# A change to a kernel

A Trainium2 kernel in raw Bass. Each change is traced through the code before it is run; then its result is given, and at the end why.

## The inputs

From the reference program:

~~~python
kernel_name = 'mk_adaln_d1_jaxref_r8_5b7c06'
~~~

The reference program's inputs, by name, type and shape:

~~~text
L0_attn_u: float32 [32, 256, 128]
L0_attn_pre_norm_w: float32 [128]
L0_attn_in_proj_w: float32 [384, 128]
L0_attn_short_w: float32 [384, 1, 3]
L0_attn_short_b: float32 [384]
L0_attn_log_poles: float32 [128, 16, 1]
L0_attn_residues: float32 [128, 16]
L0_attn_D_skip: float32 [128]
L0_attn_out_proj_w: float32 [128, 128]
L0_attn_post_norm_w: float32 [128]
L0_attn_l1_w: float32 [336, 128]
L0_attn_l2_w: float32 [336, 128]
L0_attn_l3_w: float32 [128, 336]
L0_ffn_gate_w: float32 [2, 128]
L0_ffn_w1: float32 [2, 128, 512]
L0_ffn_b1: float32 [2, 512]
L0_ffn_w2: float32 [2, 512, 128]
L0_ffn_b2: float32 [2, 128]
L0_ffn_sw1: float32 [128, 512]
L0_ffn_sb1: float32 [512]
L0_ffn_sw2: float32 [512, 128]
L0_ffn_sb2: float32 [128]
L0_c: float32 [32, 128]
L0_wmod: float32 [128, 768]
~~~

## The kernel

This version passes the check below. Parts that the changes do not touch are left out, as marked.

~~~python
from contextlib import ExitStack
import concourse.bass as bass
from concourse import mybir
F32 = mybir.dt.float32
F32R = mybir.dt.float32r
BF16 = mybir.dt.bfloat16
ALU = mybir.AluOpType
ACT = mybir.ActivationFunctionType
ds = bass.ds
P = 128
LN_EPS = 1e-5
RMS_EPS = 1e-6
TILES = 4
GT = TILES * P
def pack_columns(widths):
    at, out = 0, {}
    for name, w in widths:
        out[name] = (at, at + w)
        at += w
    return out, at
def setup_columns(batch, poles, length):
    return pack_columns([("cT", batch), ("residues", poles), ("log_poles", poles), ("d_skip", 1),
                         ("short_w", 9), ("short_b", 3), ("pre_w", 1), ("post_w", 1), ("gate", 2),
                         ("ident", P), ("time", length)])
def weight_columns(hidden):
    return pack_columns([("out", P), ("down", 3 * hidden), ("up_b", 3 * hidden // P)])
def split_columns(ff, hidden):
    return pack_columns([("l1", ff), ("l2", ff), ("up", 3 * hidden), ("gate", P)])
def adaln_block(nc, x, setup, wmod, win, weights, raw, l3w, rows, out, batch, length, poles, ff, hidden):
    TOK = batch * length
    NG = TOK // GT
    NT = TOK // P
    SEQ = GT // length
    FFC = 3
    FW = ff // FFC
    UP = 3 * hidden // P
    CG = 8
    NCG = P // CG
    PARTS = 3
    REG = PARTS * CG * NT
    HW = 3 * P
    SLOTS = 4
# ... lines 43 to 46 left out
    raw_w = split_w - P
    MOD = 7
    with ExitStack() as ctx:
        def sb(name, shape, dt=F32):
            return ctx.enter_context(nc.sbuf_tensor(name, shape, dt))
        def sem(name):
            return ctx.enter_context(nc.semaphore(name))
        bank = [ctx.enter_context(nc.psum_tensor(f"bank{i}", [P, 512], F32)) for i in range(8)]
        filt_dram = nc.dram_tensor("filter_parts", [P, PARTS * HW], BF16)
        mod_dram = nc.dram_tensor("modulation", [batch, MOD * P], F32)
# ... lines 57 to 60 left out
        w_lo = sb("w_lo", [P, split_w], F32R)
        res = sb("res", [P, TOK])
        x2T = sb("x2T", [P, TOK])
        xv = sb("xv", [P, NCG * REG], BF16)
        y_all = xv[:, :].bitcast(F32)
# ... lines 66 to 72 left out
        gate_diff = sb("gate_diff", [P, 1])
        with ExitStack() as early:
            def sb1(name, width, dt=F32):
                return early.enter_context(nc.sbuf_tensor(name, [P, width], dt))
# ... lines 77 to 83 left out
        hid = sb("hid", [P, UP * GT])
        mlp = sb("mlp", [FW, FFC * GT])
        yx, y2, yc, xin, ffo, cent2 = (sb(n, [P, GT]) for n in ("yx", "y2", "yc", "xin", "ffo", "cent2"))
        znorm = hn2 = yx
        zT, h2T, h2T1, h2T0 = ([sb(f"{n}_{h}", [P, GT], F32R) for h in ("hi", "lo")] for n in ("zT", "h2T", "h2T1", "h2T0"))
        mod3 = sb("mod3", [P, SEQ * 4 * P])
        modg = sb("modg", [P, SEQ * P])
        junk2 = sb("junk2", [P, GT], BF16)
        def C(name):
            return cst[:, sc[name][0]:sc[name][1]]
        def W(name):
            return w_sb[:, wc[name][0]:wc[name][1]]
        ident = C("ident")
        decay = [y_all[:, i * length:(i + 1) * length] for i in range(4)]
        filt = y_all[:, 4 * length:5 * length]
        filt_r = y_all[:, 5 * length:6 * length]
        filt_p = xv[:, 14 * length:14 * length + PARTS * HW]
        mod_at = 16 * length
        mod_sb = y_all[0:batch, mod_at:mod_at + MOD * P]
        bias2 = y_all[0:batch, mod_at + MOD * P:mod_at + (MOD + 3) * P]
        sign = y_all[0:batch, mod_at + (MOD + 3) * P:mod_at + (MOD + 5) * P]
        taps_row = y_all[:, mod_at + (MOD + 5) * P:mod_at + (MOD + 11) * P]
        win_sb = y_all[:, mod_at + (MOD + 11) * P:mod_at + (MOD + 14) * P]
        time = y_all[:, mod_at + (MOD + 14) * P:mod_at + (MOD + 14) * P + length]
        raw_sb = x2T[:, TOK - raw_w:TOK]
        wmod_sb = x2T[:, TOK - raw_w - 6 * P:TOK - raw_w]
        names = """setup_in time_in wmod_in win_in raw_in w_in x_in0 x_in1 rows_in mod_out filt_out silu mod_mm mod_a mod_b mod_c mod_ready
        half_set decay_done filt_acc filt_d filt_1 filt_2 filt_3 filt_ready win_scaled w_hi_s w_lo_s gate_set
        mod1_in bn1 mvar1 veps1 rstd1_s cent_s h_s sumsq1_s meps1 rms1_s hnorm_s trh hT_s z_s zx2_s acc_s x2_s tap1 conv_s
        xvT_s trx xv1_s rest_s xv2_s rest_free
        conv_mm y_act y_dve
        yc_s trY yx_s up_mm up_act up_dve outp y2_s sumsq2 meps2 rms2 znorm_s trZ zT_hi zT_lo l3_mm xu_g xu_s ag_s xn_s
        bn2 mvar2 veps2 rstd2_s cent2_s h2_s trH h2T_hi h2T_lo router x1_s x0_s down_mm down_free addb fin
        xin_in mod3_in modg_in stored""".split()
        S = {n: sem(n) for n in names}
        toep_in = [sem(f"toep_in{i}") for i in range(SLOTS)]
        passed = {str(e.engine): sem(f"passed{i}") for i, e in enumerate((nc.scalar, nc.vector, nc.gpsimd))}
        block = ctx.enter_context(nc.Block())
        x_tok = x.rearrange("(t p) c -> p t c", p=P)
        xin3 = xin[:, :].rearrange("p (t c) -> p t c", c=P)
        out_tok = out.rearrange("(t p) c -> p t c", p=P)
        res3 = res[:, :].rearrange("p (t c) -> p t c", c=P)
        def hold(engine, name, value):
            engine.wait_ge(S[name], value)
            engine.sem_inc(passed[str(engine.engine)], 1)
        def tok(s, j):
            return res[:, ds(s * GT + j * P, P)]
        def group(s):
            return res[:, ds(s * GT, GT)]
        def by_channel(ap):
            return ap.rearrange("p (j g c) -> p g c j", j=TILES, c=CG)
        def packed(ap):
            return ap.rearrange("p (g c j) -> p g c j", j=TILES, c=CG)
        def xv_part(n, s):
            v = xv[:, :].rearrange("p (g q) -> p g q", q=REG)[:, :, n * CG * NT:(n + 1) * CG * NT]
            return v.rearrange("p g (c t) -> p g c t", t=NT)[:, :, :, ds(s * TILES, TILES)]
        def y_group(s):
            v = y_all.rearrange("p (g q) -> p g q", q=REG // 2)[:, :, 0:CG * NT]
            return v.rearrange("p g (c t) -> p g c t", t=NT)[:, :, :, ds(s * TILES, TILES)]
        def mod_rows(first, count, s):
            v = mod_dram.ap()[ds(s * SEQ, SEQ), first * P:(first + count) * P]
            return bass.AP(tensor=v.tensor, offset=v.offset, ap=[[0, P]] + [list(d) for d in v.ap])
        def mod_tile(t, row, rows, b):
            at = (b * rows + row) * P
            return t[:, at:at + P]
        def per_sequence(t, row, rows):
            v = t[:, :].rearrange("p (b r c) -> p b r c", b=SEQ, r=rows)[:, :, row:row + 1, :]
            return v.to_broadcast([P, SEQ, TILES // SEQ, P])
        def tiles(ap):
            return ap.rearrange("p (b q c) -> p b q c", b=SEQ, c=P)
        P1_LAG = 4
        def phase1(engine, step):
            for s in range(P1_LAG):
                step(s, s % 2)
            with engine.Fori(P1_LAG // 2, NG // 2) as h:
                step(h * 2, 0, True)
                step(h * 2 + 1, 1, True)
            for s in range(NG, NG + P1_LAG):
                step(s, s % 2)
        def z_bank(n, odd_step, lag):
            return bank[(1, 5)[(odd_step + lag) % 2] + n]
        def has(s, g_lag, loop):
            return loop or 0 <= s - g_lag < NG
        def phase3(engine, step):
            step(0, True, False)
            with engine.Fori(1, NG) as s:
                step(s, True, True)
            step(NG, False, True)
        KS = UP + 2 * FFC
        UB = bank[4:8]
        def up_filled(s, k):
            return s * KS - UP + k + 1
        def up_emptied(s, k):
            return s * (KS // 2) - UP // 2 + k // 2 + 1
        @block.sync
        def _(sp):
            def row_copies(dst, first, count, partitions):
                src = bass.AP(tensor=rows.tensor, offset=first * P, ap=[[0, partitions], [1, count * P]])
                sp.dma_start(dst, src).then_inc(S["rows_in"], 16)
            sp.dma_start(cst[:, :], setup[:, 0:setup_w - length]).then_inc(S["setup_in"], 16)
            sp.dma_start(time, setup[:, setup_w - length:]).then_inc(S["time_in"], 16)
            sp.dma_start(wmod_sb, wmod).then_inc(S["wmod_in"], 16)
            row_copies(bias2, 0, 3, batch)
            row_copies(taps_row, 3, 6, P)
            sp.dma_start(win_sb, win).then_inc(S["win_in"], 16)
            sp.dma_start(res3[:, 0:P1_LAG * TILES, :], x_tok[:, 0:P1_LAG * TILES, :]).then_inc(S["x_in0"], 16)
            sp.dma_start(raw_sb, raw).then_inc(S["raw_in"], 16)
            sp.wait_ge(S["mod_ready"], 1)
            sp.dma_start(mod_dram.ap(), mod_sb).then_inc(S["mod_out"], 16)
            sp.wait_ge(S["mod_out"], 16)
            sp.dma_start(mod1[:, :], mod_rows(0, 2, 0)).then_inc(S["mod1_in"], 16)
            sp.dma_start(res3[:, P1_LAG * TILES:, :], x_tok[:, P1_LAG * TILES:, :]).then_inc(S["x_in1"], 16)
            sp.dma_start(w_sb[:, :], weights).then_inc(S["w_in"], 16)
            sp.dma_start(l3_sb[:, :], l3w).then_inc(S["w_in"], 16)
            sp.wait_ge(S["filt_ready"], 1)
            sp.dma_start(filt_dram.ap(), filt_p).then_inc(S["filt_out"], 16)
            sp.wait_ge(S["filt_out"], 16)
            def load_toeplitz(cg, slot):
                src = filt_dram.ap()[ds(cg * CG, CG), 0:1]
                rows = bass.AP(tensor=src.tensor, offset=src.offset, ap=[[1, P], [HW, CG * PARTS], [1, 2 * P]])
                dst = toep[:, slot * toep_w:(slot + 1) * toep_w].rearrange("p (r k) -> p r k", k=2 * P)
                sp.dma_start(dst, rows).then_inc(toep_in[slot], 16)
            for slot in range(SLOTS):
                load_toeplitz(slot, slot)
            def load_mod1(s):
                sp.wait_ge(S["h_s"], s)
                sp.dma_start(mod1[:, :], mod_rows(0, 2, s)).then_inc(S["mod1_in"], 16)
            with sp.Fori(1, NG) as s:
                load_mod1(s)
            with sp.Fori(1, NCG // SLOTS) as r:
                for slot in range(SLOTS):
                    sp.wait_ge(S["conv_mm"], (r - 1) * SLOTS + slot + 1)
                    load_toeplitz(r * SLOTS + slot, slot)
            sp.wait_ge(S["conv_mm"], NCG)
            sp.dma_start(xin3, x_tok[:, 0:TILES, :]).then_inc(S["xin_in"], 16)
            sp.dma_start(mod3[:, :], mod_rows(2, 4, 0)).then_inc(S["mod3_in"], 16)
            def step(s, mixer, ffn, last=False):
                if mixer and not last:
                    sp.wait_ge(S["xn_s"], s + 1)
                    sp.dma_start(xin3, x_tok[:, ds((s + 1) * TILES, TILES), :]).then_inc(S["xin_in"], 16)
                    sp.wait_ge(S["addb"], s + 1)
                    sp.dma_start(mod3[:, :], mod_rows(2, 4, s + 1)).then_inc(S["mod3_in"], 16)
                if ffn:
                    sp.wait_ge(S["fin"], s)
                    sp.dma_start(out_tok[:, ds((s - 1) * TILES, TILES), :], res3[:, ds((s - 1) * TILES, TILES), :]).then_inc(S["stored"], 16)
                if mixer:
                    if ffn:
                        sp.wait_ge(S["down_free"], s + 1)
                    sp.dma_start(modg[:, :], mod_rows(6, 1, s)).then_inc(S["modg_in"], 16)
            step(0, True, False)
            with sp.Fori(1, NG - 1) as s:
                step(s, True, True)
            step(NG - 1, True, True, last=True)
            step(NG, False, True)
            sp.wait_ge(S["stored"], 16 * NG)
        @block.scalar
        def _(act):
            act.wait_ge(S["setup_in"], 16)
            act.activation(silu_c[:, :], C("cT"), ACT.Silu).then_inc(S["silu"], 1)
            act.wait_ge(S["time_in"], 16)
            for n in range(poles):
                if n >= 4:
                    act.wait_ge(S["filt_acc"], n - 3)
                lp = C("log_poles")[:, n:n + 1]
                act.activation(decay[n % 4], time, ACT.Exp, scale=lp).then_inc(S["decay_done"], 1)
            act.wait_ge(S["raw_in"], 16)
            l12, ups = slice(0, 2 * ff), slice(2 * ff, raw_w)
            act.activation(w_hi[:, l12], raw_sb[:, l12], ACT.Copy, scale=C("post_w"))
            act.activation(w_hi[:, ups], raw_sb[:, ups], ACT.Copy)
            act.wait_ge(S["gate_set"], 1)
            act.activation(w_hi[:, raw_w:], ident, ACT.Identity, scale=0.0, bias=gate_diff[:, :]).then_inc(S["w_hi_s"], 1)
            def step(s, odd, loop=False):
                if has(s, 2, loop):
                    hold(act, "rms1_s", s - 1)
                    if has(s, 3, loop):
                        hold(act, "trh", s - 2)
                    for j in range(TILES):
                        i = act.activation(hnorm[:, j * P:(j + 1) * P], tok(s - 2, j), ACT.Copy, scale=rms[:, j:j + 1])
                    i.then_inc(S["hnorm_s"], 1)
                if has(s, 2, loop):
                    act.wait_ge(S["trh"], s - 1)
                    act.activation(hT[odd][:, :], bank[0][:, :], ACT.Copy).then_inc(S["hT_s"], 1)
                if has(s, 1, loop):
                    hold(act, "h_s", s)
                    for j in range(TILES):
                        i = act.activation(bank[7][:, j * P:(j + 1) * P], tok(s - 1, j), ACT.Square, accum_out=sumsq[:, j:j + 1])
                    i.then_inc(S["sumsq1_s"], 1)
                if has(s, 3, loop):
                    for n, (k, dst, scale) in enumerate(((1, acc1, C("short_w")[:, 5:6]), (2, accv, 1.0))):
                        hold(act, "z_s", (s - 3) * 2 + n + 1)
                        if has(s, 4, loop):
                            hold(act, "xvT_s", s - 3)
                        act.activation(dst[:, :], z_bank(n, odd, 3)[:, :], ACT.Identity, scale=scale,
                                       bias=C("short_b")[:, k:k + 1]).then_inc(S["acc_s"], 1)
                if has(s, 3, loop):
                    hold(act, "zx2_s", s - 2)
                    act.activation(x2T[:, ds((s - 3) * GT, GT)], bank[3][:, :], ACT.Identity,
                                   bias=C("short_b")[:, 0:1]).then_inc(S["x2_s"], 1)
                if has(s, 4, loop):
                    hold(act, "trx", s - 3)
                    act.activation(xv_part(0, s - 4), by_channel(bank[4][:, :]), ACT.Copy).then_inc(S["xv1_s"], 1)
            phase1(act, step)
            def put(cg, b):
                hold(act, "conv_mm", cg + 1)
                act.activation(y_all[:, ds(cg * (REG // 2), CG * NT)], bank[4 + b][:, :], ACT.Copy).then_inc(S["y_act"], 1)
            act.sem_inc(S["y_act"], 1)
            with act.Fori(0, NCG // SLOTS) as r:
                for b in range(0, SLOTS, 2):
                    put(r * SLOTS + b, b)
            def relu(s, k):
                act.wait_ge(S["up_mm"], up_filled(s, k))
                act.activation(hid[:, k * GT:(k + 1) * GT], UB[k % 4][:, :], ACT.Relu,
                               bias=W("up_b")[:, k:k + 1]).then_inc(S["up_act"], 1)
            def step3(s, mixer, ffn):
# ... lines 298 to 320 left out
                if mixer:
                    for n in range(FFC):
                        k = UP + 2 * n
                        act.wait_ge(S["up_mm"], up_filled(s, k))
                        act.activation(mlp[:, n * GT:(n + 1) * GT], UB[k % 4][0:FW, :], ACT.Gelu_apprx_tanh).then_inc(S["up_act"], 1)
                    act.wait_ge(S["trH"], s + 1)
                    act.activation(h2T[0][:, :], bank[1][:, :], ACT.Copy).then_inc(S["h2T_hi"], 1)
            phase3(act, step3)
        @block.vector
        def _(dve):
            dve.wait_ge(S["setup_in"], 16)
            dve.wait_ge(S["mod_mm"], 1)
            m = bank[5][0:batch, :]
            m2 = bank[6][0:batch, 0:2 * P]
            def row(n, count=1):
                return mod_sb[:, n * P:(n + count) * P]
            dve.wait_ge(S["rows_in"], 32)
            dve.tensor_scalar(row(0), m[:, P:2 * P], 1.0, None, ALU.add)
            dve.tensor_copy(row(1), m[:, 0:P])
            dve.tensor_scalar(row(3), m2[:, 0:P], 1.0, None, ALU.add)
            dve.tensor_copy(row(4), m[:, 3 * P:4 * P])
            dve.tensor_scalar(sign[:, 0:P], m[:, 2 * P:3 * P], 0.0, 2.0, ALU.is_ge, ALU.mult)
            dve.tensor_scalar(sign[:, P:2 * P], m2[:, P:2 * P], 0.0, 2.0, ALU.is_ge, ALU.mult)
            dve.tensor_copy(row(2), m[:, 2 * P:3 * P])
            dve.tensor_copy(row(6), m2[:, P:2 * P])
            dve.tensor_tensor(bias2[:, 0:P], bias2[:, 0:P], bias2[:, P:2 * P], ALU.add).then_inc(S["mod_a"], 1)
            dve.wait_ge(S["mod_a"], 1)
            dve.tensor_tensor(bias2[:, 0:P], bias2[:, 0:P], bias2[:, 2 * P:3 * P], ALU.add)
            dve.tensor_scalar(sign, sign, -1.0, None, ALU.add)
            for n in (2, 6):
                i = dve.scalar_tensor_tensor(row(n), row(n), -1.0, row(n), ALU.mult, ALU.max)
            i.then_inc(S["mod_b"], 1)
            dve.wait_ge(S["mod_b"], 1)
            for n, at_s in ((2, 0), (6, P)):
                i = dve.scalar_tensor_tensor(row(n), row(n), 0.25, sign[:, at_s:at_s + P], ALU.max, ALU.mult)
            i.then_inc(S["mod_c"], 1)
            dve.wait_ge(S["mod_c"], 1)
            dve.tensor_tensor(row(5), row(6), bias2[:, 0:P], ALU.mult).then_inc(S["mod_ready"], 1)
            for n in range(poles):
                dve.wait_ge(S["decay_done"], n + 1)
                r = C("residues")[:, n:n + 1]
                if n == 0:
                    dve.tensor_scalar(filt, decay[0], r, None, ALU.mult).then_inc(S["filt_acc"], 1)
                else:
                    dve.wait_ge(S["filt_acc"], n)
                    dve.scalar_tensor_tensor(filt, decay[n % 4], r, filt, ALU.mult, ALU.add).then_inc(S["filt_acc"], 1)
            dve.memset(filt_p, 0.0).then_inc(S["filt_d"], 1)
            dve.wait_ge(S["filt_acc"], poles)
            dve.tensor_tensor(filt[:, 0:1], filt[:, 0:1], C("d_skip"), ALU.add).then_inc(S["filt_d"], 1)
            dve.wait_ge(S["filt_d"], 2)
            taps = [filt_p[:, n * HW + P - 1:n * HW + P - 1 + length] for n in range(PARTS)]
            dve.tensor_copy(taps[0], filt).then_inc(S["filt_1"], 1)
            dve.wait_ge(S["filt_1"], 1)
            dve.tensor_tensor(filt_r, filt, taps[0], ALU.subtract).then_inc(S["filt_2"], 1)
            dve.wait_ge(S["filt_2"], 1)
            dve.tensor_copy(taps[1], filt_r).then_inc(S["filt_3"], 1)
            dve.wait_ge(S["filt_3"], 1)
            dve.tensor_tensor(taps[2], filt_r, taps[1], ALU.subtract).then_inc(S["filt_ready"], 1)
            dve.wait_ge(S["win_in"], 16)
            dve.tensor_scalar(win_x1[:, :], win_sb[:, P:2 * P], C("pre_w"), None, ALU.mult)
            for k in range(3):
                for n, at_w in enumerate((0, 2 * P)):
                    at = (3 * n + k) * P
                    i = dve.scalar_tensor_tensor(win_taps[:, at:at + P], win_sb[:, at_w:at_w + P], C("pre_w"), taps_row[:, at:at + P],
                                                 ALU.mult, ALU.mult)
            i.then_inc(S["win_scaled"], 1)
            dve.tensor_tensor(gate_diff[:, :], C("gate")[:, 1:2], C("gate")[:, 0:1], ALU.subtract).then_inc(S["gate_set"], 1)
            dve.wait_ge(S["w_hi_s"], 1)
            high = w_hi[:, :].bitcast(F32)
            dve.scalar_tensor_tensor(w_lo[:, 0:2 * ff], raw_sb[:, 0:2 * ff], C("post_w"), high[:, 0:2 * ff], ALU.mult, ALU.subtract)
            dve.tensor_tensor(w_lo[:, 2 * ff:raw_w], raw_sb[:, 2 * ff:], high[:, 2 * ff:raw_w], ALU.subtract)
            dve.scalar_tensor_tensor(w_lo[:, raw_w:], high[:, raw_w:], -1.0, gate_diff[:, :].to_broadcast([P, P]),
                                     ALU.mult, ALU.add).then_inc(S["w_lo_s"], 1)
            dve.wait_ge(S["mod_out"], 16)
            dve.wait_ge(S["filt_out"], 16)
            def normalise(s, dst, cent, rows, scale_row, shift_row, tag, rstd_tag):
                for j in range(TILES):
                    i = dve.scalar_tensor_tensor(cent(j), tok(s, j), mv[:, 2 * j:2 * j + 1],
                                                 mod_tile(rows, scale_row[0], scale_row[1], j * P // length),
                                                 ALU.subtract, ALU.mult)
                i.then_inc(S[tag], 1)
                dve.wait_ge(S[tag], s + 1)
                dve.wait_ge(S[rstd_tag], s + 1)
                for j in range(TILES):
                    i = dve.scalar_tensor_tensor(dst(j), cent(j), rstd[:, j:j + 1],
                                                 mod_tile(rows, shift_row[0], shift_row[1], j * P // length),
                                                 ALU.mult, ALU.add)
                return i
            def statistics(s, bn, mvar):
                for j in range(TILES):
                    i = dve.bn_stats(stats[:, 6 * j:6 * j + 6], tok(s, j))
                i.then_inc(S[bn], 1)
                hold(dve, bn, s + 1)
                for j in range(TILES):
                    i = dve.bn_aggr(mv[:, 2 * j:2 * j + 2], stats[:, 6 * j:6 * j + 6])
                i.then_inc(S[mvar], 1)
                dve.wait_ge(S[mvar], s + 1)
            def step(s, odd, loop=False):
                if has(s, 0, loop):
                    dve.wait_ge(S["x_in0"], 16)
                    if loop:
                        dve.wait_ge(S["x_in1"], 16)
                    statistics(s, "bn1", "mvar1")
                if has(s, 3, loop):
                    def tap(lag):
                        v = acc1[:, :].rearrange("p (b t) -> p b t", t=length)[:, :, lag:length]
                        z = z_bank(0, odd, 3)[:, :].rearrange("p (b t) -> p b t", t=length)[:, :, 0:length - lag]
                        return dve.scalar_tensor_tensor(v, z, C("short_w")[:, 5 - lag:6 - lag], v, ALU.mult, ALU.add)
                    dve.wait_ge(S["acc_s"], (s - 3) * 2 + 1)
                    tap(1).then_inc(S["tap1"], 1)
                    dve.wait_ge(S["tap1"], s - 2)
                    tap(2).then_inc(S["conv_s"], 1)
                if has(s, 4, loop):
                    dve.wait_ge(S["xv1_s"], s - 3)
                    dve.wait_ge(S["rest_free"], s - 3)
                    dve.tensor_tensor(packed(rest[:, :]), by_channel(bank[4][:, :]), xv_part(0, s - 4),
                                      ALU.subtract).then_inc(S["rest_s"], 1)
                if has(s, 0, loop):
                    dve.wait_ge(S["mod1_in"], (s + 1) * 16)
                    normalise(s, lambda j: tok(s, j), lambda j: tok(s, j), mod1, (0, 2), (1, 2), "cent_s", "rstd1_s").then_inc(S["h_s"], 1)
            dve.sem_inc(S["rest_s"], 1)
            phase1(dve, step)
            def put(cg, b):
                dve.wait_ge(S["conv_mm"], cg + 1)
                dve.tensor_copy(y_all[:, ds(cg * (REG // 2), CG * NT)], bank[4 + b][:, :]).then_inc(S["y_dve"], 1)
            dve.sem_inc(S["y_dve"], 1)
            with dve.Fori(0, NCG // SLOTS) as r:
                for b in range(1, SLOTS, 2):
                    put(r * SLOTS + b, b)
            def relu(s, k):
                dve.wait_ge(S["up_mm"], up_filled(s, k))
                dve.tensor_scalar(hid[:, k * GT:(k + 1) * GT], UB[k % 4][:, :], W("up_b")[:, k:k + 1], 0.0,
                                  ALU.add, ALU.max).then_inc(S["up_dve"], 1)
            def low_part(parts, src, done):
                dve.tensor_tensor(parts[1][:, :], src, parts[0][:, :].bitcast(F32), ALU.subtract).then_inc(S[done], 1)
            def step3(s, mixer, ffn):
                if mixer:
                    dve.wait_ge(S["trY"], s + 1)
                    dve.tensor_tensor(yx[:, :], bank[0][:, :], x2T[:, ds(s * GT, GT)], ALU.mult).then_inc(S["yx_s"], 1)
                if ffn:
                    dve.wait_ge(S["router"], s)
# ... lines 462 to 465 left out
                if mixer:
                    dve.wait_ge(S["outp"], s + 1)
                    dve.tensor_tensor(y2[:, :], bank[2][:, :], group(s), ALU.add).then_inc(S["y2_s"], 1)
                if ffn:
                    for k in (3, 5, 7, 9):
# ... lines 471 to 476 left out
                if mixer:
                    for n in range(FFC):
# ... lines 479 to 481 left out
                        m = mlp[:, n * GT:(n + 1) * GT]
                        dve.tensor_tensor(m, UB[k % 4][0:FW, :], m, ALU.mult).then_inc(S["up_dve"], 1)
                    dve.wait_ge(S["l3_mm"], s + 1)
                    dve.wait_ge(S["xu_s"], s + 1)
                    dve.tensor_tensor(tiles(y2[:, :]), tiles(bank[2][:, :]), per_sequence(mod3, 0, 4), ALU.mult).then_inc(S["ag_s"], 1)
                    dve.wait_ge(S["ag_s"], s + 1)
                    dve.tensor_tensor(group(s), y2[:, :], xin[:, :], ALU.add).then_inc(S["xn_s"], 1)
                    hold(dve, "xn_s", s + 1)
                    statistics(s, "bn2", "mvar2")
                    normalise(s, lambda j: hn2[:, j * P:(j + 1) * P], lambda j: cent2[:, j * P:(j + 1) * P], mod3, (1, 4), (2, 4), "cent2_s", "rstd2_s").then_inc(S["h2_s"], 1)
                if mixer:
                    dve.wait_ge(S["h2T_hi"], s + 1)
                    low_part(h2T, bank[1][:, :], "h2T_lo")
                if ffn:
                    dve.wait_ge(S["down_mm"], s)
                    dve.wait_ge(S["modg_in"], s * 16)
                    dve.tensor_tensor(tiles(ffo[:, :]), tiles(bank[3][:, :]), per_sequence(modg, 0, 1), ALU.mult).then_inc(S["down_free"], 1)
            dve.sem_inc(S["down_free"], 1)
            phase3(dve, step3)
        @block.gpsimd
        def _(pool):
            pool.sem_inc(S["rest_free"], 1)
            pool.memset(half[:, :], -0.5).then_inc(S["half_set"], 1)
            pool.wait_ge(S["half_set"], 1)
            pool.wait_ge(S["mod_out"], 16)
            def inverse_root(dst, src, mul, eps, mid, done, n):
                pool.tensor_scalar(dst, src, mul, eps, ALU.mult, ALU.add).then_inc(S[mid], 1)
                pool.wait_ge(S[mid], n)
                pool.tensor_tensor(dst, dst, half[:, :], ALU.pow).then_inc(S[done], 1)
            var = mv[:, :].rearrange("p (j k) -> p j k", k=2)[:, :, 1]
            def step(s, odd, loop=False):
                if has(s, 0, loop):
                    hold(pool, "mvar1", s + 1)
                    if has(s, 1, loop):
                        hold(pool, "h_s", s)
                    inverse_root(rstd[:, :], var, 1.0, LN_EPS, "veps1", "rstd1_s", s + 1)
                if has(s, 1, loop):
                    hold(pool, "sumsq1_s", s)
                    if has(s, 2, loop):
                        hold(pool, "hnorm_s", s - 1)
                    inverse_root(rms[:, :], sumsq[:, :], 1.0 / P, RMS_EPS, "meps1", "rms1_s", s)
                if has(s, 3, loop):
                    pool.wait_ge(S["conv_s"], s - 2)
                    pool.wait_ge(S["acc_s"], (s - 2) * 2)
                    if has(s, 4, loop):
                        pool.wait_ge(S["trx"], s - 3)
                    a, v, dst = (t[:, :].rearrange("p (j t) -> p j t", t=P) for t in (acc1, accv, xvT))
                    pool.tensor_tensor(dst[:, :, ::-1], a, v, ALU.mult).then_inc(S["xvT_s"], 1)
                if has(s, 4, loop):
                    pool.wait_ge(S["rest_s"], s - 2)
                    pool.tensor_copy(xv_part(1, s - 4), packed(rest[:, :])).then_inc(S["xv2_s"], 1)
                    pool.wait_ge(S["xv2_s"], s - 3)
                    pool.tensor_tensor(xv_part(2, s - 4), packed(rest[:, :]), xv_part(1, s - 4), ALU.subtract).then_inc(S["rest_free"], 1)
            phase1(pool, step)
            def copy_y(s):
                pool.tensor_copy(by_channel(yc[:, :]), y_group(s)).then_inc(S["yc_s"], 1)
# ... lines 538 to 540 left out
            def finish(g):
                pool.wait_ge(S["down_free"], g + 2)
                pool.wait_ge(S["addb"], g + 1)
                pool.tensor_tensor(group(g), group(g), ffo[:, :], ALU.add).then_inc(S["fin"], 1)
            def step3(s, mixer, ffn, done=False, last=False):
                if ffn:
                    pool.wait_ge(S["x1_s"], s)
# ... lines 548 to 552 left out
                if mixer:
# ... lines 554 to 556 left out
                    pool.wait_ge(S["xin_in"], (s + 1) * 16)
                    pool.tensor_tensor(tiles(cent2[:, :]), tiles(y2[:, :]), per_sequence(mod3, 0, 4), ALU.mult).then_inc(S["xu_g"], 1)
                    pool.wait_ge(S["xu_g"], s + 1)
                    pool.tensor_tensor(xin[:, :], xin[:, :], cent2[:, :], ALU.add).then_inc(S["xu_s"], 1)
                    if not last:
                        pool.wait_ge(S["trY"], s + 1)
# ... lines 563 to 577 left out
        def _(pe):
            pe.wait_ge(S["silu"], 1)
            pe.wait_ge(S["wmod_in"], 16)
            pe.matmul(bank[5][0:batch, :], silu_c[:, :], wmod_sb[:, 0:512], start=True, stop=True)
            pe.matmul(bank[6][0:batch, 0:256], silu_c[:, :], wmod_sb[:, 512:768], start=True, stop=True).then_inc(S["mod_mm"], 1)
            pe.wait_ge(S["win_scaled"], 1)
            def transposes(dst, src):
                for j in range(TILES):
                    i = pe.transpose(dst[:, j * P:(j + 1) * P], src[:, j * P:(j + 1) * P], ident)
                return i
            def by_sequence(ap):
                return ap.rearrange("p (b t) -> p b t", t=length)
            def with_taps(dst, h, first):
                for lag in range(3):
                    at = (first + 2 - lag) * P
                    i = pe.matmul(by_sequence(dst[:, :])[:, :, lag:], win_taps[:, at:at + P],
                                  by_sequence(h[:, :])[:, :, 0:length - lag], start=lag == 0, stop=lag == 2,
                                  skip_group_check=True)
                return i
            def step(s, odd, loop=False):
                if has(s, 2, loop):
                    pe.wait_ge(S["hnorm_s"], s - 1)
                    if has(s, 3, loop):
                        pe.wait_ge(S["hT_s"], s - 2)
                    transposes(bank[0], hnorm).then_inc(S["trh"], 1)
                if has(s, 4, loop):
                    pe.wait_ge(S["xvT_s"], s - 3)
                    pe.wait_ge(S["rest_s"], s - 3)
                    transposes(bank[4], xvT).then_inc(S["trx"], 1)
                if has(s, 3, loop):
                    if has(s, 4, loop):
                        pe.wait_ge(S["x2_s"], s - 3)
                    with_taps(bank[3], hT[1 - odd], 0).then_inc(S["zx2_s"], 1)
                if has(s, 2, loop):
                    pe.wait_ge(S["hT_s"], s - 1)
                    if has(s, 4, loop):
                        pe.wait_ge(S["conv_s"], s - 3)
                    pe.matmul(z_bank(0, odd, 2)[:, :], win_x1[:, :], hT[odd][:, :], start=True, stop=True).then_inc(S["z_s"], 1)
                    if has(s, 4, loop):
                        pe.wait_ge(S["acc_s"], (s - 3) * 2)
                    with_taps(z_bank(1, odd, 2), hT[odd], 3).then_inc(S["z_s"], 1)
            phase1(pe, step)
            pe.wait_ge(S["rest_free"], NG + 1)
            with pe.Fori(0, NCG // SLOTS) as r:
                for slot in range(SLOTS):
                    pe.wait_ge(toep_in[slot], (r + 1) * 16)
                    if slot % 2 == 0:
                        pe.wait_ge(S["y_act"], r * 2 + slot // 2 + 1)
                    else:
                        pe.wait_ge(S["y_dve"], r * 2 + slot // 2 + 1)
                    dst = bank[4 + slot][:, :].rearrange("p (c b h) -> p c b h", c=CG, h=2)
                    for c in range(CG):
                        T = toep[:, slot * toep_w + c * PARTS * 2 * P:slot * toep_w + (c + 1) * PARTS * 2 * P]
# ... lines 631 to 642 left out
                    i.then_inc(S["conv_mm"], 1)
            pe.wait_ge(S["w_lo_s"], 1)
            pe.wait_ge(S["w_in"], 32)
            def up_free(s, k):
                before = (s, k - 4) if k >= 4 else (s - 1, KS - 2 + k if k < 2 else KS - 6 + k)
                if isinstance(s, int) and s == 0 and k - 4 < UP:
                    return
                pe.wait_ge(S["up_act" if k % 2 == 0 else "up_dve"], up_emptied(*before))
            def split_matmul(dst, column, width, src):
                for w, x, first, last in ((w_hi, src[0], True, False), (w_hi, src[1], False, False), (w_lo, src[0], False, True)):
                    i = pe.matmul(dst, w[:, column:column + width], x[:, :], start=first, stop=last)
                return i
            def up(s, k, src):
                up_free(s, k)
                split_matmul(UB[k % 4][:, :], fc["up"][0] + k * P, P, src).then_inc(S["up_mm"], 1)
            def down(tile, chunks, done=False):
                for n in chunks:
                    i = pe.matmul(bank[3][:, tile * P:(tile + 1) * P], hid[:, n * GT + tile * P:n * GT + (tile + 1) * P],
                                  W("down")[:, n * P:(n + 1) * P], start=n == 0, stop=n == UP - 1)
                if done:
                    i.then_inc(S["down_mm"], 1)
            def step3(s, mixer, ffn):
# ... lines 665 to 667 left out
                if ffn:
                    pe.wait_ge(S["h2T_hi"], s)
                    pe.wait_ge(S["h2T_lo"], s)
                    split_matmul(bank[2][:, :], fc["gate"][0], P, h2T).then_inc(S["router"], 1)
                    for k in range(0, 3):
                        up(s, k, h2T)
# ... lines 674 to 726 left out
def kernel(**inputs):
# ... lines 728 to 732 left out
    batch, length, d = u.shape
    poles, ff, hidden = a["attn_residues"].shape[1], a["attn_l1_w"].shape[0], a["ffn_sw1"].shape[1]
    f = np.float32
    def chunks(w, rows):
        return w.reshape(-1, rows, w.shape[-1]).transpose(1, 0, 2).reshape(rows, -1)
# ... lines 738 to 741 left out
        np.broadcast_to(np.arange(length, dtype=f), (d, length))], axis=1)
# ... lines 743 to 755 left out
    aps = {k: nc.dram_tensor(k, v.shape, mybir.dt.from_np(v.dtype), kind="ExternalInput").ap() for k, v in arrays.items()}
    out = nc.dram_tensor("out", (batch * length, d), F32, kind="ExternalOutput").ap()
# ... lines 758 to 762 left out
~~~

## The check

Each version is built for the chip and then run in the instruction-level simulator with its race detector on. The run must end, and the outputs must be finite and agree with the reference within bounds. A version can fail by a data race, a semaphore race, a deadlock, NaN or inf, wrong values, a read of memory that it has not written, or a refusal by the build. The simulator fills memory that was never written with NaN and refuses most reads of bytes that still belong to an earlier tile.

## Change 1, to the kernel above

~~~diff
--- before.py
+++ after.py
@@ -94,21 +94,24 @@
         def W(name):
             return w_sb[:, wc[name][0]:wc[name][1]]
         ident = C("ident")
-        decay = [y_all[:, i * length:(i + 1) * length] for i in range(4)]
-        filt = y_all[:, 4 * length:5 * length]
-        filt_r = y_all[:, 5 * length:6 * length]
-        filt_p = xv[:, 14 * length:14 * length + PARTS * HW]
-        mod_at = 16 * length
+        P1_LAG = 4
+        DECAYS = 8
+        wmod_at = TOK - raw_w - 6 * P
+        filt_at = wmod_at - (DECAYS + 3) * length - PARTS * HW // 2
+        decay = [x2T[:, filt_at + i * length:filt_at + (i + 1) * length] for i in range(DECAYS)]
+        filt, filt_r, time = (x2T[:, filt_at + i * length:filt_at + (i + 1) * length] for i in range(DECAYS, DECAYS + 3))
+        filt_p = x2T[:, wmod_at - PARTS * HW // 2:wmod_at].bitcast(BF16)
+        assert filt_at >= GT
+        mod_at = 0
         mod_sb = y_all[0:batch, mod_at:mod_at + MOD * P]
         bias2 = y_all[0:batch, mod_at + MOD * P:mod_at + (MOD + 3) * P]
         sign = y_all[0:batch, mod_at + (MOD + 3) * P:mod_at + (MOD + 5) * P]
         taps_row = y_all[:, mod_at + (MOD + 5) * P:mod_at + (MOD + 11) * P]
         win_sb = y_all[:, mod_at + (MOD + 11) * P:mod_at + (MOD + 14) * P]
-        time = y_all[:, mod_at + (MOD + 14) * P:mod_at + (MOD + 14) * P + length]
         raw_sb = x2T[:, TOK - raw_w:TOK]
         wmod_sb = x2T[:, TOK - raw_w - 6 * P:TOK - raw_w]
-        names = """setup_in time_in wmod_in win_in raw_in w_in x_in0 x_in1 rows_in mod_out filt_out silu mod_mm mod_a mod_b mod_c mod_ready
-        half_set decay_done filt_acc filt_d filt_1 filt_2 filt_3 filt_ready win_scaled w_hi_s w_lo_s gate_set
+        names = """setup_in time_in wmod_in win_in raw_in w_in x_in0 x_in1 x_in2 rows_in mod_out filt_out silu mod_mm mod_a mod_b mod_c mod_ready
+        half_set decay_done filt_acc filt_zero filt_d filt_1 filt_2 filt_3 filt_ready win_scaled w_hi_s w_lo_s gate_set
         mod1_in bn1 mvar1 veps1 rstd1_s cent_s h_s sumsq1_s meps1 rms1_s hnorm_s trh hT_s z_s zx2_s acc_s x2_s tap1 conv_s
         xvT_s trx xv1_s rest_s xv2_s rest_free
         conv_mm y_act y_dve
@@ -151,10 +154,11 @@
             return v.to_broadcast([P, SEQ, TILES // SEQ, P])
         def tiles(ap):
             return ap.rearrange("p (b q c) -> p b q c", b=SEQ, c=P)
-        P1_LAG = 4
-        def phase1(engine, step):
+        def phase1(engine, step, setup_part=None):
             for s in range(P1_LAG):
                 step(s, s % 2)
+                if setup_part:
+                    setup_part(s)
             with engine.Fori(P1_LAG // 2, NG // 2) as h:
                 step(h * 2, 0, True)
                 step(h * 2 + 1, 1, True)
@@ -181,8 +185,8 @@
                 src = bass.AP(tensor=rows.tensor, offset=first * P, ap=[[0, partitions], [1, count * P]])
                 sp.dma_start(dst, src).then_inc(S["rows_in"], 16)
             sp.dma_start(cst[:, :], setup[:, 0:setup_w - length]).then_inc(S["setup_in"], 16)
+            sp.dma_start(wmod_sb, wmod).then_inc(S["wmod_in"], 16)
             sp.dma_start(time, setup[:, setup_w - length:]).then_inc(S["time_in"], 16)
-            sp.dma_start(wmod_sb, wmod).then_inc(S["wmod_in"], 16)
             row_copies(bias2, 0, 3, batch)
             row_copies(taps_row, 3, 6, P)
             sp.dma_start(win_sb, win).then_inc(S["win_in"], 16)
@@ -192,11 +196,21 @@
             sp.dma_start(mod_dram.ap(), mod_sb).then_inc(S["mod_out"], 16)
             sp.wait_ge(S["mod_out"], 16)
             sp.dma_start(mod1[:, :], mod_rows(0, 2, 0)).then_inc(S["mod1_in"], 16)
-            sp.dma_start(res3[:, P1_LAG * TILES:, :], x_tok[:, P1_LAG * TILES:, :]).then_inc(S["x_in1"], 16)
+            def load_x(first, end, done):
+                tiles_of = slice(first * TILES, end * TILES)
+                sp.dma_start(res3[:, tiles_of, :], x_tok[:, tiles_of, :]).then_inc(S[done], 16)
+            def load_mod1(s):
+                sp.wait_ge(S["h_s"], s)
+                sp.dma_start(mod1[:, :], mod_rows(0, 2, s)).then_inc(S["mod1_in"], 16)
+            load_x(P1_LAG, 2 * P1_LAG, "x_in1")
+            load_mod1(1)
+            load_x(2 * P1_LAG, NG, "x_in2")
+            load_mod1(2)
             sp.dma_start(w_sb[:, :], weights).then_inc(S["w_in"], 16)
             sp.dma_start(l3_sb[:, :], l3w).then_inc(S["w_in"], 16)
             sp.wait_ge(S["filt_ready"], 1)
             sp.dma_start(filt_dram.ap(), filt_p).then_inc(S["filt_out"], 16)
+            load_mod1(3)
             sp.wait_ge(S["filt_out"], 16)
             def load_toeplitz(cg, slot):
                 src = filt_dram.ap()[ds(cg * CG, CG), 0:1]
@@ -204,11 +218,9 @@
                 dst = toep[:, slot * toep_w:(slot + 1) * toep_w].rearrange("p (r k) -> p r k", k=2 * P)
                 sp.dma_start(dst, rows).then_inc(toep_in[slot], 16)
             for slot in range(SLOTS):
+                load_mod1(P1_LAG + slot)
                 load_toeplitz(slot, slot)
-            def load_mod1(s):
-                sp.wait_ge(S["h_s"], s)
-                sp.dma_start(mod1[:, :], mod_rows(0, 2, s)).then_inc(S["mod1_in"], 16)
-            with sp.Fori(1, NG) as s:
+            with sp.Fori(P1_LAG + SLOTS, NG) as s:
                 load_mod1(s)
             with sp.Fori(1, NCG // SLOTS) as r:
                 for slot in range(SLOTS):
@@ -242,10 +254,10 @@
             act.activation(silu_c[:, :], C("cT"), ACT.Silu).then_inc(S["silu"], 1)
             act.wait_ge(S["time_in"], 16)
             for n in range(poles):
-                if n >= 4:
-                    act.wait_ge(S["filt_acc"], n - 3)
+                if n >= DECAYS:
+                    act.wait_ge(S["filt_acc"], n - DECAYS + 1)
                 lp = C("log_poles")[:, n:n + 1]
-                act.activation(decay[n % 4], time, ACT.Exp, scale=lp).then_inc(S["decay_done"], 1)
+                act.activation(decay[n % DECAYS], time, ACT.Exp, scale=lp).then_inc(S["decay_done"], 1)
             act.wait_ge(S["raw_in"], 16)
             l12, ups = slice(0, 2 * ff), slice(2 * ff, raw_w)
             act.activation(w_hi[:, l12], raw_sb[:, l12], ACT.Copy, scale=C("post_w"))
@@ -282,7 +294,13 @@
                 if has(s, 4, loop):
                     hold(act, "trx", s - 3)
                     act.activation(xv_part(0, s - 4), by_channel(bank[4][:, :]), ACT.Copy).then_inc(S["xv1_s"], 1)
-            phase1(act, step)
+            def setup_part(s):
+                if s == P1_LAG - 1:
+                    act.wait_ge(S["mod_out"], 16)
+                    act.wait_ge(S["filt_out"], 16)
+                    act.wait_ge(S["win_scaled"], 1)
+                    act.wait_ge(S["w_lo_s"], 1)
+            phase1(act, step, setup_part)
             def put(cg, b):
                 hold(act, "conv_mm", cg + 1)
                 act.activation(y_all[:, ds(cg * (REG // 2), CG * NT)], bank[4 + b][:, :], ACT.Copy).then_inc(S["y_act"], 1)
@@ -329,6 +347,7 @@
         @block.vector
         def _(dve):
             dve.wait_ge(S["setup_in"], 16)
+            dve.tensor_tensor(gate_diff[:, :], C("gate")[:, 1:2], C("gate")[:, 0:1], ALU.subtract).then_inc(S["gate_set"], 1)
             dve.wait_ge(S["mod_mm"], 1)
             m = bank[5][0:batch, :]
             m2 = bank[6][0:batch, 0:2 * P]
@@ -363,36 +382,37 @@
                     dve.tensor_scalar(filt, decay[0], r, None, ALU.mult).then_inc(S["filt_acc"], 1)
                 else:
                     dve.wait_ge(S["filt_acc"], n)
-                    dve.scalar_tensor_tensor(filt, decay[n % 4], r, filt, ALU.mult, ALU.add).then_inc(S["filt_acc"], 1)
-            dve.memset(filt_p, 0.0).then_inc(S["filt_d"], 1)
+                    dve.scalar_tensor_tensor(filt, decay[n % DECAYS], r, filt, ALU.mult, ALU.add).then_inc(S["filt_acc"], 1)
             dve.wait_ge(S["filt_acc"], poles)
             dve.tensor_tensor(filt[:, 0:1], filt[:, 0:1], C("d_skip"), ALU.add).then_inc(S["filt_d"], 1)
-            dve.wait_ge(S["filt_d"], 2)
-            taps = [filt_p[:, n * HW + P - 1:n * HW + P - 1 + length] for n in range(PARTS)]
-            dve.tensor_copy(taps[0], filt).then_inc(S["filt_1"], 1)
-            dve.wait_ge(S["filt_1"], 1)
-            dve.tensor_tensor(filt_r, filt, taps[0], ALU.subtract).then_inc(S["filt_2"], 1)
-            dve.wait_ge(S["filt_2"], 1)
-            dve.tensor_copy(taps[1], filt_r).then_inc(S["filt_3"], 1)
-            dve.wait_ge(S["filt_3"], 1)
-            dve.tensor_tensor(taps[2], filt_r, taps[1], ALU.subtract).then_inc(S["filt_ready"], 1)
-            dve.wait_ge(S["win_in"], 16)
-            dve.tensor_scalar(win_x1[:, :], win_sb[:, P:2 * P], C("pre_w"), None, ALU.mult)
-            for k in range(3):
-                for n, at_w in enumerate((0, 2 * P)):
-                    at = (3 * n + k) * P
-                    i = dve.scalar_tensor_tensor(win_taps[:, at:at + P], win_sb[:, at_w:at_w + P], C("pre_w"), taps_row[:, at:at + P],
-                                                 ALU.mult, ALU.mult)
-            i.then_inc(S["win_scaled"], 1)
-            dve.tensor_tensor(gate_diff[:, :], C("gate")[:, 1:2], C("gate")[:, 0:1], ALU.subtract).then_inc(S["gate_set"], 1)
-            dve.wait_ge(S["w_hi_s"], 1)
+            def scale_win():
+                dve.wait_ge(S["win_in"], 16)
+                dve.wait_ge(S["rows_in"], 32)
+                dve.tensor_scalar(win_x1[:, :], win_sb[:, P:2 * P], C("pre_w"), None, ALU.mult)
+                for k in range(3):
+                    for n, at_w in enumerate((0, 2 * P)):
+                        at = (3 * n + k) * P
+                        i = dve.scalar_tensor_tensor(win_taps[:, at:at + P], win_sb[:, at_w:at_w + P], C("pre_w"), taps_row[:, at:at + P],
+                                                     ALU.mult, ALU.mult)
+                i.then_inc(S["win_scaled"], 1)
+            def split_filter():
+                taps = [filt_p[:, n * HW + P - 1:n * HW + P - 1 + length] for n in range(PARTS)]
+                dve.wait_ge(S["filt_zero"], 1)
+                dve.wait_ge(S["filt_d"], 1)
+                dve.tensor_copy(taps[0], filt).then_inc(S["filt_1"], 1)
+                dve.wait_ge(S["filt_1"], 1)
+                dve.tensor_tensor(filt_r, filt, taps[0], ALU.subtract).then_inc(S["filt_2"], 1)
+                dve.wait_ge(S["filt_2"], 1)
+                dve.tensor_copy(taps[1], filt_r).then_inc(S["filt_3"], 1)
+                dve.wait_ge(S["filt_3"], 1)
+                dve.tensor_tensor(taps[2], filt_r, taps[1], ALU.subtract).then_inc(S["filt_ready"], 1)
             high = w_hi[:, :].bitcast(F32)
-            dve.scalar_tensor_tensor(w_lo[:, 0:2 * ff], raw_sb[:, 0:2 * ff], C("post_w"), high[:, 0:2 * ff], ALU.mult, ALU.subtract)
-            dve.tensor_tensor(w_lo[:, 2 * ff:raw_w], raw_sb[:, 2 * ff:], high[:, 2 * ff:raw_w], ALU.subtract)
-            dve.scalar_tensor_tensor(w_lo[:, raw_w:], high[:, raw_w:], -1.0, gate_diff[:, :].to_broadcast([P, P]),
-                                     ALU.mult, ALU.add).then_inc(S["w_lo_s"], 1)
-            dve.wait_ge(S["mod_out"], 16)
-            dve.wait_ge(S["filt_out"], 16)
+            def split_mlp_weights():
+                dve.wait_ge(S["w_hi_s"], 1)
+                dve.scalar_tensor_tensor(w_lo[:, 0:2 * ff], raw_sb[:, 0:2 * ff], C("post_w"), high[:, 0:2 * ff], ALU.mult, ALU.subtract)
+                dve.scalar_tensor_tensor(w_lo[:, raw_w:], high[:, raw_w:], -1.0, gate_diff[:, :].to_broadcast([P, P]), ALU.mult, ALU.add)
+            def split_ffn_weights():
+                dve.tensor_tensor(w_lo[:, 2 * ff:raw_w], raw_sb[:, 2 * ff:], high[:, 2 * ff:raw_w], ALU.subtract).then_inc(S["w_lo_s"], 1)
             def normalise(s, dst, cent, rows, scale_row, shift_row, tag, rstd_tag):
                 for j in range(TILES):
                     i = dve.scalar_tensor_tensor(cent(j), tok(s, j), mv[:, 2 * j:2 * j + 1],
@@ -420,6 +440,7 @@
                     dve.wait_ge(S["x_in0"], 16)
                     if loop:
                         dve.wait_ge(S["x_in1"], 16)
+                        dve.wait_ge(S["x_in2"], 16)
                     statistics(s, "bn1", "mvar1")
                 if has(s, 3, loop):
                     def tap(lag):
@@ -439,7 +460,7 @@
                     dve.wait_ge(S["mod1_in"], (s + 1) * 16)
                     normalise(s, lambda j: tok(s, j), lambda j: tok(s, j), mod1, (0, 2), (1, 2), "cent_s", "rstd1_s").then_inc(S["h_s"], 1)
             dve.sem_inc(S["rest_s"], 1)
-            phase1(dve, step)
+            phase1(dve, step, lambda s: (scale_win, split_filter, split_mlp_weights, split_ffn_weights)[s]())
             def put(cg, b):
                 dve.wait_ge(S["conv_mm"], cg + 1)
                 dve.tensor_copy(y_all[:, ds(cg * (REG // 2), CG * NT)], bank[4 + b][:, :]).then_inc(S["y_dve"], 1)
@@ -501,6 +522,7 @@
         @block.gpsimd
         def _(pool):
             pool.sem_inc(S["rest_free"], 1)
+            pool.memset(filt_p, 0.0).then_inc(S["filt_zero"], 1)
             pool.memset(half[:, :], -0.5).then_inc(S["half_set"], 1)
             pool.wait_ge(S["half_set"], 1)
             pool.wait_ge(S["mod_out"], 16)
~~~

### Trace

1. Hunks in order.
 - Views: `decay` (now 8), `filt`, `filt_r`, `time` and `filt_p` move from `y_all`/`xv` into `x2T` below `wmod_sb`; `mod_at` becomes 0. Semaphores `x_in2` and `filt_zero` are added.
 - `phase1` gains `setup_part`, called after prologue steps 0..3.
 - sync: wmod and time DMAs swap; the x load splits into `x_in1`/`x_in2`; `load_mod1(1..7)` is unrolled among other DMAs; the loop starts at 8.
 - scalar: decay ring depth 8; waits on `mod_out`, `filt_out`, `win_scaled`, `w_lo_s` after step 3.
 - vector: `gate_diff` first; win scaling, filter split and both weight splits become setup parts; waits on `mod_out` and `filt_out` go; the `filt_p` memset goes; a wait on `x_in2` is added.
 - gpsimd: memset of `filt_p`, incrementing `filt_zero`.

2. Sizes. `bank[4 + slot]` is split as `(c b h)` with c=8, h=2, and `y_all[..., CG * NT]` is filled from a 512-wide bank, so NT=64 and TOK=8192, NG=16. Two tiles per sequence give length=256 and SEQ=2. HW=384. The line defining `split_w` is left out. `w_lo[:, 2 * ff:raw_w]` and `fc["up"]` show raw_w = 2·ff + 3·hidden. DVE relu indices reach 9, so UP is at least 10. FW ≤ 128 gives ff ≤ 384. With UP=12, raw_w ≤ 768+1536=2304; wmod_at ≥ 8192−2304−768=5120; filt_at = wmod_at − 11·256 − 576 ≥ 1728. The assert against GT=512 holds with margin.

3. Do the new views overlap? Decays take filt_at..+2048, then filt, filt_r and time to +2816, which equals wmod_at−576. `filt_p` takes 576 fp32 columns, or 1152 bf16 = PARTS*HW. `wmod_sb` and `raw_sb` follow. All are disjoint. In `y_all` the modulation views end at 21·128=2688 of 12288 columns. The bf16 view starts on a 4-byte boundary, so operand alignment (the Trainium skill's SBUF page: a multiple of the element size) is met. The bitcast is of a column slice rather than of a whole tensor; the shape doubles exactly and no printed rule bars it, a small residual risk.

4. Who overwrites x2T while set-up data live there? ACT writes `x2T[:, ds((s - 3) * GT, GT)]`. At s=3 that is columns 0..511, below filt_at. At s=4 it is 512..1023, and `setup_part(3)` precedes it. Its waits cover each reader: `filt_out` (DMA reading `filt_p`, and behind it `filt_ready`, the Pool memset and the DVE reads of `filt`/`filt_r`); `w_lo_s` (DVE reads of `raw_sb`, `split_mlp_weights` included, because it sits earlier in the strict-FIFO DVE queue and the increment is on the last instruction); `mod_out` (behind it `mod_ready`, `mod_mm`, the PE reads of `wmod_sb`). The `time` DMA was waited for by ACT itself. Decay reads precede `filt_ready`. This closes.

5. Who overwrites xv while modulation data live at its front? First writes are at s=4. ACT `xv_part(0, 0)` comes after `mod_out` and `win_scaled`, so `win_sb` and `taps_row` are consumed. Pool `xv_part(1, 0)` waits `rest_s` ≥ 2, a DVE instruction in step 4, after `scale_win`, and Pool waited `mod_out` at its start. The later DVE `put` has lost its own `mod_out` wait, but `conv_mm` follows PE's `rest_free` wait, which follows Pool. Ordered.

6. Decay ring. At n=8 ACT waits `filt_acc` ≥ 1, the increment of the instruction reading decay[0]; at n=9, ≥ 2. DVE reads `decay[n % DECAYS]`. The ring matches on both sides.

7. Filter split. Before: the memset and the d_skip add gave `filt_d`=2. Now `filt_zero` ≥ 1 and `filt_d` ≥ 1, each with one incrementer. The first `tensor_copy` follows both, so the Pool zeros and the DVE taps are ordered. Each later link waits on filt_1, filt_2, filt_3. The taps end at 127+256=383 < 384. GpSimd memset into SBUF is legal.

8. Could the synchronisation loop close on itself? By hand:
 - SP: mod_out, mod1(0), x_in1, then waits h_s ≥ 1.
 - DVE step 0 needs x_in0, mod1_in 16 and rstd1_s 1; Pool gives the last after mod_out. h_s=1, SP loads mod1(1).
 - DVE `scale_win` needs win_in and rows_in 32, both issued earlier. PE is released.
 - DVE step 1 needs mod1_in 32; h_s=2. SP: x_in2, mod1(2), weights, waits filt_ready. DVE `split_filter` gives it with no SP input beyond what has run.
 - DVE step 2 needs mod1_in 48, issued by `load_mod1(2)` before the filt_ready wait. h_s=3 releases `load_mod1(3)`.
 - `split_mlp_weights` needs w_hi_s; ACT gives it before phase1 after raw_in and gate_set, the latter now at the head of DVE.

9. Step 3. DVE waits acc_s ≥ 1. ACT step 3 waits z_s ≥ 1 from PE step 2, which waits hnorm_s ≥ 1 and hT_s ≥ 1 from ACT step 2, which rests on rms1_s ≥ 1 from Pool step 1. ACT's x2 write waits zx2_s ≥ 1 from PE step 3, which needs hnorm_s ≥ 2, given by ACT step 3's opening. None needs a later setup part. DVE then needs mod1_in 64 and rstd1_s 4; Pool gives the latter at the head of its step 3 after h_s ≥ 3. DVE runs `split_ffn_weights`, w_lo_s=1, and ACT leaves its four waits. No cycle.

10. Middle and last SP trips. Slots 0..3 load mod1(4..7) with waits h_s ≥ 4..7; DVE in the loop waits mod1_in 80..128. The Fori runs 8..15, so totals are 16 loads and mod1_in=256, matching DVE's last wait (15+1)·16. Each load follows DVE's own wait on the previous one, so no count can be met by a different DMA. `toep_in[slot]` still gets one first load each.

11. x loads. `x_in0` covers tiles 0..15 for steps 0..3; `x_in1` 16..31, `x_in2` 32..63. Loop steps wait for both. The two DMAs use separate semaphores, which meets the DMA page's warning about sharing one between two in flight.

12. `gate_diff` is read by DVE in `split_mlp_weights` far from its write. The wait on w_hi_s follows ACT's gate_set wait, so completion is carried. `w_lo` has three disjoint writes; the last column range is written in part 2, and w_lo_s fires later in the same queue. PE waits w_lo_s.

13. PSUM. The modulation matmuls fill banks 5 and 6. The first reuse is `z_bank` at s=3 (bank 5/6); s=2 takes 1/2. PE enters phase1 only after win_scaled, which is behind every DVE read of banks 5 and 6. ACT's Square scratch is bank 7. No clash.

14. Early-scope buffers are left out (lines 77 to 83). The change moves no allocation, and `toep` loads start later than before, with the phase-3 reuse still behind conv_mm. Nothing printed points to a fault.

15. Weighing. No fault was found. The riskiest new access is ACT's x2T write at s=4 over decay, filter and raw weights, closed by `act.wait_ge(S["filt_out"], 16)` and `act.wait_ge(S["w_lo_s"], 1)`. The sliced bitcast and the unprinted lines are what doubt remains. The forecast is a pass.

Verdict before the run: it passes the check (chance of passing: 87 in 100).

### Result

The version passed the check.

## Why change 1 passed

A near version failed with a semaphore race:

~~~text
SemaphoreRace: DVE (I-3218) waits for semaphore $107 x_in1 >= 16, which can be met by SP (I-64) (incremented it to 16) and also by SP (I-67) (incremented it to 32): on hardware the wait may pass after either.
~~~

From that version to this one:

~~~diff
--- before.py
+++ after.py
@@ -111,5 +111,5 @@
         raw_sb = x2T[:, TOK - raw_w:TOK]
         wmod_sb = x2T[:, TOK - raw_w - 6 * P:TOK - raw_w]
-        names = """setup_in time_in wmod_in win_in raw_in w_in x_in0 x_in1 rows_in mod_out filt_out silu mod_mm mod_a mod_b mod_c mod_ready
+        names = """setup_in time_in wmod_in win_in raw_in w_in x_in0 x_in1 x_in2 rows_in mod_out filt_out silu mod_mm mod_a mod_b mod_c mod_ready
         half_set decay_done filt_acc filt_zero filt_d filt_1 filt_2 filt_3 filt_ready win_scaled w_hi_s w_lo_s gate_set
         mod1_in bn1 mvar1 veps1 rstd1_s cent_s h_s sumsq1_s meps1 rms1_s hnorm_s trh hT_s z_s zx2_s acc_s x2_s tap1 conv_s
@@ -197,13 +197,13 @@
             sp.wait_ge(S["mod_out"], 16)
             sp.dma_start(mod1[:, :], mod_rows(0, 2, 0)).then_inc(S["mod1_in"], 16)
-            def load_x(first, end):
+            def load_x(first, end, done):
                 tiles_of = slice(first * TILES, end * TILES)
-                sp.dma_start(res3[:, tiles_of, :], x_tok[:, tiles_of, :]).then_inc(S["x_in1"], 16)
+                sp.dma_start(res3[:, tiles_of, :], x_tok[:, tiles_of, :]).then_inc(S[done], 16)
             def load_mod1(s):
                 sp.wait_ge(S["h_s"], s)
                 sp.dma_start(mod1[:, :], mod_rows(0, 2, s)).then_inc(S["mod1_in"], 16)
-            load_x(P1_LAG, 2 * P1_LAG)
+            load_x(P1_LAG, 2 * P1_LAG, "x_in1")
             load_mod1(1)
-            load_x(2 * P1_LAG, NG)
+            load_x(2 * P1_LAG, NG, "x_in2")
             load_mod1(2)
             sp.dma_start(w_sb[:, :], weights).then_inc(S["w_in"], 16)
@@ -441,4 +441,5 @@
                     if loop:
                         dve.wait_ge(S["x_in1"], 16)
+                        dve.wait_ge(S["x_in2"], 16)
                     statistics(s, "bn1", "mvar1")
                 if has(s, 3, loop):
~~~

The split x load could most easily have broken. `load_x(P1_LAG, 2 * P1_LAG, "x_in1")` fills tiles 16 to 31, and `load_x(2 * P1_LAG, NG, "x_in2")` fills tiles 32 to 63. Each DMA increments its own semaphore, and DVE waits for 16 on both before `statistics` in the loop.

In the near version `load_x` always incremented `x_in1`, and the only loop wait on these two loads was `x_in1` >= 16. The message names SP (I-64), which took it to 16, and SP (I-67), which took it to 32, as increments that can both meet DVE (I-3218). The rule behind the message: an increment that a wait does not count must be ordered after the wait or after the increments that the wait counts, and here neither holds. The DMA page of the Trainium skill gives the chip side: engines finish independently, so increments of two DMAs sharing a semaphore can mix. Besides, even a clean 16 there covers one load only.

The moved buffers hold too. ACT waits for `mod_out`, `filt_out`, `win_scaled` and `w_lo_s` after step 3, before its `x2T` and `xv` writes of step 4 onward.

The trace in hindsight. The forecast was right. Step 11 decided the point that the near version broke: "The two DMAs use separate semaphores". Steps 4, 5 and 8 to 10 close the moved buffers and the interleaved loads.

Step 15 is false in "ACT's x2T write at s=4 over decay, filter and raw weights". At s=4 the write covers columns 512 to 1023, as step 4 says, while step 2 puts `filt_at` at 1728 or more. On those sizes s=6, columns 1536 to 2047, is the earliest that could reach it.

Step 2 took UP=12 as a guess beside left-out lines, and step 14 rested on unprinted allocations. The build settles the sliced `bitcast(BF16)` and the `filt_at` assert.

To carry over. When one DMA load is split in two, check that each part has its own semaphore, or that the only wait is for the full sum, or that the second part is issued only after the wait for the first or after the first has completed, and that the consumer waits for every part before its first read.
